# A change to a kernel

A Trainium2 kernel in raw Bass. Each change is traced through the code before it is run; then its result is given, and at the end why.

## The inputs

From the reference program:

~~~python
kernel_name = 'mk_dlrm_tower_d1_rec_r8_c8d6f2'
~~~

The reference program's inputs, by name, type and shape:

~~~text
r_gnn_feature: float32 [1024, 128]
ids: int32 [1024, 33]
tbl_0: float32 [1250, 128]
tbl_1: float32 [1000, 128]
tbl_2: float32 [125000, 128]
tbl_3: float32 [1250, 128]
tbl_4: float32 [1000, 128]
tbl_5: float32 [1250, 128]
tbl_6: float32 [1000, 128]
tbl_7: float32 [1000, 128]
tbl_8: float32 [12500, 128]
tbl_9: float32 [1000, 128]
tbl_10: float32 [1250, 128]
tbl_11: float32 [1000, 128]
tbl_12: float32 [1250, 128]
tbl_13: float32 [1250, 128]
tbl_14: float32 [1250, 128]
tbl_15: float32 [1000, 128]
tbl_16: float32 [1250, 128]
tbl_17: float32 [1250, 128]
tbl_18: float32 [12500, 128]
tbl_19: float32 [1000, 128]
tbl_20: float32 [1250, 128]
tbl_21: float32 [1000, 128]
tbl_22: float32 [1000, 128]
tbl_23: float32 [12500, 128]
tbl_24: float32 [1250, 128]
tbl_25: float32 [1250, 128]
tbl_26: float32 [12500, 128]
tbl_27: float32 [12500, 128]
tbl_28: float32 [1000, 128]
tbl_29: float32 [1000, 128]
tbl_30: float32 [1000, 128]
tbl_31: float32 [12500, 128]
tbl_32: float32 [12500, 128]
W_top1: float32 [384, 512]
b_top1: float32 [512]
W_top2: float32 [512, 256]
b_top2: float32 [256]
W_top3: float32 [256, 1]
L0_rec_attn_W: float32 [128, 128]
L0_rec_attn_b: float32 [128]
~~~

## The kernel

This version passes the check below. Parts that the changes do not touch are left out, as marked.

~~~python
import concourse.bass as bass
from concourse import mybir
from contextlib import ExitStack
BATCH, FIELDS, DIM, GNN = 1024, 33, 128, 128
VOCAB = [1250, 1000, 125000, 1250, 1000, 1250, 1000, 1000, 12500, 1000, 1250, 1000, 1250, 1250, 1250, 1000, 1250,
         1250, 12500, 1000, 1250, 1000, 1000, 12500, 1250, 1250, 12500, 12500, 1000, 1000, 1000, 12500, 12500]
HIDDEN1, HIDDEN2 = 512, 256
def dlrm_tower_kernel(nc, gnn_t, ids, tables, w_top1, b_top1, w_top2, b_top2, w_top3, attn_w_t, attn_b, out):
    fp32, fp32r, int32, uint32 = mybir.dt.float32, mybir.dt.float32r, mybir.dt.int32, mybir.dt.uint32
    ALU, ACT, AX = mybir.AluOpType, mybir.ActivationFunctionType, mybir.AxisListType
    P = 128
    TILES = BATCH // P
    SHIFTS = (FIELDS - 1) // 2
    PAIRS = SHIFTS * FIELDS
    HALF = PAIRS // 2
    WRAPPED = FIELDS + SHIFTS
    GROUPS, QUADS = 4, P // 4
    ITERS = QUADS // 2
    ROWS = 2 * GROUPS
    UNITS = ROWS // 2
    FINAL = 16
    FSTEPS = P // FINAL
    CHUNK = FINAL // 2
    EVEN = FIELDS + 1
    PARTS = 3 * FIELDS
    TGROUPS = (FIELDS + 3) // 4
    SPLIT = UNITS - 1
    LOW_PART_STEPS = 3
    LOW_FIELDS = FIELDS // LOW_PART_STEPS
    STEP_SLOTS = 8
    U_WEIGHTS, U_FINAL, U_NEXT = 2, 3, 3 + FSTEPS
    GATHERS = FIELDS // U_NEXT
    assert GATHERS * U_NEXT == FIELDS and U_NEXT + 2 + LOW_PART_STEPS == ITERS and U_FINAL == 3
    low_scratch = nc.dram_tensor("low_scratch", (BATCH, FIELDS, DIM), fp32).ap()
    raw_scratch = nc.dram_tensor("raw_scratch", (BATCH, FIELDS, DIM), fp32).ap()
    with ExitStack() as ctx:
        def sb(name, shape, dt=fp32):
            return ctx.enter_context(nc.sbuf_tensor(name, shape, dt))
        def sem(name):
            return ctx.enter_context(nc.semaphore(name))
# ... lines 41 to 44 left out
        inner = sb("inner", [P, UNITS, 2, PAIRS])
        inner_high = sb("inner_high", [P, SPLIT, 2, PAIRS], fp32r)
        inner_low = sb("inner_low", [P, SPLIT, 2, PAIRS], fp32r)
        fm = sb("fm", [P, 2, GROUPS, PAIRS])
        gnn = sb("gnn", [P, BATCH])
        gnn_col = sb("gnn_col", [P, 2, GROUPS, QUADS])
# ... lines 51 to 53 left out
        weights_t = sb("weights_t", [P, EVEN, P], fp32r)
        field_parts = sb("field_parts", [P, 2, CHUNK, DIM], fp32r)
        weighted = sb("weighted", [P, FINAL, FIELDS])
        attn_out = sb("attn_out", [P, BATCH])
        ident = sb("ident", [P, P])
        attn_w = sb("attn_w", [P, GNN])
# ... lines 60 to 62 left out
        w1 = sb("w1", [P, 3, HIDDEN1])
        w2 = sb("w2", [P, HIDDEN1 // P, HIDDEN2])
        w3 = sb("w3", [P, HIDDEN2 // P])
        b1 = sb("b1", [P, HIDDEN1 // P])
        b2 = sb("b2", [P, HIDDEN2 // P])
        neg_max = sb("neg_max", [P, 2])
        total = sb("total", [P, 2])
        result = sb("result", [1, BATCH])
        h1 = fields[:, :, :, :].rearrange("p a b f -> p (a b f)")[:, 0:4 * BATCH].rearrange("p (m b) -> p m b", m=4)
        h2 = rows[:, :, :].rearrange("p f d -> p (f d)")[:, 0:2 * BATCH].rearrange("p (m b) -> p m b", m=2)
        main_psum = ctx.enter_context(nc.psum_tensor("main_psum", [P, 2, 2, 512], fp32))
        scores_psum = ctx.enter_context(nc.psum_tensor("scores_psum", [P, 2, 512], fp32))
        side_psum = ctx.enter_context(nc.psum_tensor("side_psum", [P, 2, 512], fp32))
# ... lines 76 to 81 left out
        LOW_STORES = (2 * 16, 16)
        parts_loaded = [sem(f"parts_loaded{c}") for c in range(2)]
# ... lines 84 to 88 left out
        full_ready = sem("full_ready")
        staged = sem("staged")
        high_made = sem("high_made")
        split_ready = sem("split_ready")
        attn_w_split = sem("attn_w_split")
        main_done = sem("main_done")
        relu_done = sem("relu_done")
        gnn_col_cleared = sem("gnn_col_cleared")
        gnn_col_ready = sem("gnn_col_ready")
        scored = sem("scored")
# ... lines 99 to 104 left out
        weights_copied = sem("weights_copied")
        final_filled = sem("final_filled")
        final_multiplied = sem("final_multiplied")
        final_summed = sem("final_summed")
        ONE = 1
# ... lines 110 to 115 left out
        layer_filled = sem("layer_filled")
        layer_copied = sem("layer_copied")
        waits_passed = sem("waits_passed")
        SOFTMAX_STEPS = 4
        TOWER_COLUMNS = [slice(0, BATCH // 2), slice(BATCH // 2, BATCH - P), slice(BATCH - P, BATCH)]
        TOWER_BANKS = (HIDDEN1 + HIDDEN2) // P + 1
        step_banks = (side_psum, scores_psum)
        def last_slot(slot):
            if slot < 2:
                return field_parts[:, slot, :, :]
            buffer, at = ((inner_high, slot - 2) if slot < 5 else (inner_low, slot - 5))
            flat = buffer[:, :, :, :].rearrange("p u r q -> p (u r q)")
            return flat[:, CHUNK * DIM * at:CHUNK * DIM * (at + 1)].rearrange("p (b d) -> p b d", d=DIM)
        def wait(eng, semaphore, value):
            if not isinstance(value, int) or value > 0:
                eng.wait_ge(semaphore, value)
        def wait_apart(eng, *waits):
            for semaphore, value in waits:
                eng.wait_ge(semaphore, value)
                eng.sem_inc(waits_passed, 1)
        block = ctx.enter_context(nc.Block())
        @block.sync
        def _(sp):
# ... lines 139 to 158 left out
            def tile(T, has_prev, has_next):
                if has_next:
                    load_index(T + 1)
                if has_prev:
                    load_parts(T - 1)
                if has_next:
                    store_rows(T + 1)
# ... lines 166 to 179 left out
            T = TILES - 1
# ... lines 181 to 185 left out
            for chunk in range(2 * FSTEPS):
# ... lines 187 to 189 left out
                for part, source in enumerate((raw_scratch, low_scratch, raw_scratch)):
                    src = source[P * T + CHUNK * chunk:P * T + CHUNK * (chunk + 1), :, :]
                    dst = last_slot(slot)[part * FIELDS:(part + 1) * FIELDS, :, :].bitcast(fp32)
                    sp.dma_start(dst, src.rearrange("b j d -> j b d")).then_inc(last_parts_loaded[slot], 16)
            sp.wait_ge(layer_copied, TOWER_BANKS * len(TOWER_COLUMNS))
            sp.dma_start(out.rearrange("b o -> o b"), result[:, :]).then_inc(stored, 16)
            sp.wait_ge(stored, 16)
        @block.gpsimd
        def _(pool):
            def gather(T, f):
# ... lines 200 to 204 left out
                nc.gpsimd.indirect_dma_start(
                    out=rows[:, f, :], out_offset=None, in_=tables[f],
                    in_offset=bass.IndirectOffsetOnAxis(ap=index[:, f:f + 1], axis=0)).then_inc(gathered, 16)
            def set_column(T, u, s, first=False):
                t = 2 * u + s
                before = QUADS - 2 + s if first else t - 2
                if not first or s == 0 and not (isinstance(T, int) and T == 0):
                    wait_apart(pool, (scored, ITERS * T + (0 if first else u)))
                nc.gpsimd.tensor_copy(gnn_col[:, s, :, bass.ds(before, 1)].rearrange("p g o -> p (g o)"),
                                      zeros[:, :]).then_inc(gnn_col_cleared, 1)
                nc.gpsimd.tensor_copy(gnn_col[:, s, :, bass.ds(t, 1)].rearrange("p g o -> p (g o)"),
                                      gnn[:, bass.ts(T, P)].rearrange("p (g t) -> p g t", g=GROUPS)
                                      [:, :, bass.ds(t, 1)].rearrange("p g o -> p (g o)")).then_inc(gnn_col_ready, 1)
            def tile(T, has_next):
                for u in range(U_NEXT):
                    for s in range(2):
                        set_column(T, u, s, u == 0)
                    if has_next:
                        for f in range(GATHERS * u, GATHERS * (u + 1)):
                            gather(T + 1, f)
                with pool.Fori(U_NEXT, ITERS) as u:
                    for s in range(2):
                        set_column(T, u, s)
            for f in range(FIELDS):
# ... lines 229 to 241 left out
        def _(dve):
            def wrap_fields(T):
                dve.wait_ge(fields_copied, TGROUPS * (T + 1))
                f = fields[:, bass.ds(T % 2, 1), :, :].rearrange("p o b f -> p (o b) f")
                nc.vector.tensor_copy(f[:, :, FIELDS:WRAPPED], f[:, :, 0:SHIFTS]).then_inc(fields_wrapped, 1)
                dve.wait_ge(fields_wrapped, T + 1)
            def product(T, u, n):
                t = 2 * u + n // 2
                it = ITERS * T + u
                if not (isinstance(it, int) and it == 0):
                    if n == 0:
                        dve.wait_ge(main_done, ROWS * (it - 1) + 2)
                    else:
                        dve.wait_ge(split_ready, SPLIT * (it - 1) + n)
                start = (T % 2) * (P * WRAPPED) + (GROUPS // 2 * (n % 2) * QUADS + t) * WRAPPED
                row = 2 * P * WRAPPED
                left = bass.AP(fields, start, [[row, P], [QUADS * WRAPPED, 2], [0, SHIFTS], [1, FIELDS]])
                right = bass.AP(fields, start + 1, [[row, P], [QUADS * WRAPPED, 2], [1, SHIFTS], [1, FIELDS]])
                nc.vector.tensor_tensor(inner[:, n, :, :].rearrange("p r (k i) -> p r k i", k=SHIFTS), left, right,
                                        ALU.mult).then_inc(staged if n else full_ready, 1)
            def remainder(T, u, n):
                it = ITERS * T + u
                dve.wait_ge(high_made, SPLIT * it + n)
                nc.vector.tensor_tensor(inner_low[:, n - 1, :, :], inner[:, n, :, :],
                                        inner_high[:, n - 1, :, :].bitcast(fp32), ALU.subtract).then_inc(split_ready, 1)
            def iteration(T, u, after=None, between=()):
                steps = dict(enumerate(between))
                product(T, u, 0)
                for n in range(1, UNITS):
                    if steps.get(n - 1):
                        steps[n - 1]()
                    remainder(T, u, n)
                    if after:
                        product(*after, n)
            def make_low(T, third):
                n = LOW_PART_STEPS * T + third
                part = rows[:, LOW_FIELDS * third:LOW_FIELDS * (third + 1), :]
                to = low[:, third % 2, :, :]
                wait(dve, low_stored[third % 2], LOW_STORES[third % 2] * T + (16 if third == 2 else 0))
                nc.vector.tensor_scalar(to.bitcast(uint32), part.bitcast(uint32), 0xFFFFF000, None,
                                        ALU.bitwise_and).then_inc(low_masked, 1)
                dve.wait_ge(low_masked, n + 1)
                nc.vector.tensor_tensor(to, part, to, ALU.subtract).then_inc(low_made, 1)
            square = weights[:, 0:FIELDS * WRAPPED].rearrange("p (i j) -> p i j", j=WRAPPED)
            def softmax_max(T):
                dve.wait_ge(scored, ITERS * (T + 1))
                nc.vector.tensor_reduce(neg_max[:, 0:1], scores_psum[:, :, 0:HALF], AX.XY, ALU.max).then_inc(max_ready, 1)
                dve.wait_ge(max_ready, T + 1)
                nc.vector.tensor_scalar(neg_max[:, 1:2], neg_max[:, 0:1], -1.0, None, ALU.mult).then_inc(neg_max_ready, 1)
            def softmax_norm(T):
                dve.wait_ge(exp_done, T + 1)
# ... lines 293 to 308 left out
            def final(T, k, banks=side_psum):
                step = FSTEPS * T + k
                dve.wait_ge(final_filled, step + 1 + ONE)
                dve.wait_ge(final_summed, step + ONE)
                f = fields[:, bass.ds(T % 2, 1), bass.ds(FINAL * k, FINAL), 0:FIELDS].rearrange(
                    "p o (c b) f -> p (o c) b f", c=2)
                nc.vector.tensor_tensor(
                    weighted[:, :, :].rearrange("p (c b) f -> p c b f", c=2),
                    banks[:, :, 0:CHUNK * EVEN].rearrange("p c (b f) -> p c b f", f=EVEN)[:, :, :, 0:FIELDS],
                    f, ALU.mult).then_inc(final_multiplied, 1)
                dve.wait_ge(final_multiplied, step + 1 + ONE)
                nc.vector.tensor_reduce(attn_out[:, bass.ds(P * T + FINAL * k, FINAL)], weighted[:, :, :], AX.X,
                                        ALU.add).then_inc(final_summed, 1)
            def tile(T, has_prev, has_next):
# ... lines 323 to 328 left out
                    iteration(T, 1, (T, 2))
                    iteration(T, 2, (T, 3))
                iteration(T, U_FINAL, (T, U_FINAL + 1))
                with dve.Fori(U_FINAL + 1, U_NEXT + 1) as u:
                    iteration(T, u, (T, u + 1),
                              (None, None, lambda: final(T - 1, u - (U_FINAL + 1))) if has_prev else ())
                if has_prev:
                    wait_apart(dve, (weights_filled, TGROUPS * T))
                if has_next:
                    wait_apart(dve, (gathered, 16 * FIELDS * (T + 2)))
                for third in range(LOW_PART_STEPS):
                    u = U_NEXT + 1 + third
                    iteration(T, u, (T, u + 1), (lambda: make_low(T + 1, third),) if has_next else ())
                if has_next:
                    iteration(T, ITERS - 1, (T + 1, 0), (lambda: wrap_fields(T + 1),))
                else:
                    iteration(T, ITERS - 1)
            dve.sem_inc(final_multiplied, ONE)
            dve.sem_inc(final_summed, ONE)
            nc.vector.memset(weights[:, :], 0.0)
            nc.vector.memset(weights_t[:, :, :].bitcast(fp32), 0.0).then_inc(buffers_cleared, 1)
            dve.wait_ge(consts_loaded, 48)
            nc.vector.tensor_copy(attn_w_high[:, :], attn_w[:, :]).then_inc(attn_w_split, 1)
# ... lines 352 to 357 left out
            for third in range(LOW_PART_STEPS):
                make_low(0, third)
            wrap_fields(0)
            for n in range(1, UNITS):
                product(0, 0, n)
            tile(0, False, True)
            with dve.Fori(1, TILES - 1) as T:
# ... lines 365 to 373 left out
        def _(act):
            def relu(T, u, b):
                n = P * T + ROWS * u + b
                s, g = b // GROUPS, b % GROUPS
                act.wait_ge(main_done, n + 1)
                if b == 0:
                    wait(act, scored, ITERS * T + u)
                nc.scalar.activation(fm[:, s, g, :].rearrange("p (c h) -> p c h", c=2), main_psum[:, b % 2, :, 0:HALF],
                                     ACT.Relu, bias=attn_bias[:, 0:1]).then_inc(relu_done, 1)
            def exponentials(T):
                act.wait_ge(neg_max_ready, T + 1)
                at = weights[:, :].rearrange("p (i w) -> p w i", w=WRAPPED + 1)[:, 1:1 + SHIFTS, :]
                nc.scalar.activation(at.rearrange("p (c k) i -> p c k i", c=2),
                                     scores_psum[:, :, 0:HALF].rearrange("p c (k i) -> p c k i", i=FIELDS),
                                     ACT.Exp, bias=neg_max[:, 1:2], accum_out=total[:, 0:1]).then_inc(exp_done, 1)
# ... lines 389 to 394 left out
            def copy_fields(T, m):
# ... lines 396 to 398 left out
                nc.scalar.activation(f, side_psum[:, m % 2, 0:n * P].rearrange("p (f b) -> p f b", b=P),
                                     ACT.Copy).then_inc(fields_copied, 1)
            def high(T, u, n):
                it = ITERS * T + u
                act.wait_ge(staged, SPLIT * it + n)
                if not (isinstance(it, int) and it == 0):
                    act.wait_ge(main_done, ROWS * (it - 1) + 2 * (n + 1))
                nc.scalar.activation(inner_high[:, n - 1, :, :], inner[:, n, :, :], ACT.Copy).then_inc(high_made, 1)
            def iteration(T, u, after=None, also=None):
                for b in range(ROWS):
                    relu(T, u, b)
                    if after and b % 2 == 1 and b // 2 >= 1:
                        high(*after, b // 2)
                    if also:
                        also(b)
                if also:
                    also(ROWS)
            def tile(T, has_prev, has_next):
                def after_scores(b):
                    if b == GROUPS:
                        exponentials(T - 1)
                iteration(T, 0, (T, 1), after_scores if has_prev else None)
                iteration(T, 1, (T, 2))
                iteration(T, U_WEIGHTS, (T, U_WEIGHTS + 1), (lambda m: copy_weights(T - 1, m)) if has_prev else None)
                with act.Fori(U_FINAL, U_NEXT) as u:
                    iteration(T, u, (T, u + 1))
                if has_prev:
                    act.wait_ge(final_multiplied, FSTEPS * T + ONE)
                iteration(T, U_NEXT, (T, U_NEXT + 1), (lambda m: copy_fields(T + 1, m)) if has_next else None)
                with act.Fori(U_NEXT + 1, ITERS - 1) as u:
                    iteration(T, u, (T, u + 1))
                iteration(T, ITERS - 1, (T + 1, 0) if has_next else None)
            def tower(part, bank):
                cols = TOWER_COLUMNS[part]
                width = cols.stop - cols.start
                jobs = [(h1[:, m, cols], b1[:, m:m + 1]) for m in range(HIDDEN1 // P)]
                jobs += [(h2[:, m, cols], b2[:, m:m + 1]) for m in range(HIDDEN2 // P)]
                for to, bias in jobs:
                    act.wait_ge(layer_filled, bank + 1)
                    nc.scalar.activation(to, main_psum[:, bank % 2, 0, 0:width], ACT.Relu,
                                         bias=bias).then_inc(layer_copied, 1)
                    bank += 1
                act.wait_ge(layer_filled, bank + 1)
                nc.scalar.activation(result[0:1, cols], main_psum[0:1, bank % 2, 0, 0:width],
                                     ACT.Copy).then_inc(layer_copied, 1)
                return bank + 1
            for m in range(TGROUPS):
                copy_fields(0, m)
            act.wait_ge(consts_loaded, 48)
            act.wait_ge(buffers_cleared, 1)
            for n in range(1, UNITS):
                high(0, 0, n)
            tile(0, False, True)
            with act.Fori(1, TILES - 1) as T:
                tile(T, True, True)
            tile(TILES - 1, True, False)
            exponentials(TILES - 1)
            act.wait_ge(tower_loaded, 80)
            bank = tower(0, 0)
            for m in range(TGROUPS):
                copy_weights(TILES - 1, m)
            bank = tower(1, bank)
            tower(2, bank)
        @block.tensor
        def _(pe):
            def main(T, u, b):
                n = P * T + ROWS * u + b
                unit, row = b // 2, b % 2
                if row == 0:
                    it = ITERS * T + u
                    if unit == 0:
                        pe.wait_ge(full_ready, it + 1)
                    else:
                        pe.wait_ge(split_ready, SPLIT * it + unit)
                wait(pe, relu_done, n - 1)
                for c in range(2):
                    half = slice(c * HALF, (c + 1) * HALF)
                    if unit == 0:
                        passes = [(attn_w, inner[:, 0, row, half])]
                    else:
                        high, low_ = inner_high[:, unit - 1, row, half], inner_low[:, unit - 1, row, half]
                        passes = [(attn_w_high, high), (attn_w_low, high), (attn_w_high, low_)]
                    for i, (w, x) in enumerate(passes):
                        last = nc.tensor.matmul(main_psum[:, b % 2, c, 0:HALF], w[:, :], x, start=i == 0,
                                                stop=i == len(passes) - 1)
                last.then_inc(main_done, 1)
            def score(T, u, start=False, stop=False):
                it = ITERS * T + u
                pe.wait_ge(relu_done, ROWS * (it + 1))
                pe.wait_ge(gnn_col_ready, 2 * (it + 1))
                if start:
                    wait(pe, exp_done, T)
                for s in range(2):
                    for c in range(2):
                        for g in range(GROUPS):
                            last = nc.tensor.matmul(
                                scores_psum[QUADS * g:QUADS * (g + 1), c, 0:HALF], gnn_col[:, s, g, :],
                                fm[:, s, g, c * HALF:(c + 1) * HALF], start=start and s == 0, stop=stop and s == 1)
                last.then_inc(scored, 1)
            def transpose_weights(T, m):
                if m == 0:
                    pe.wait_ge(parts_ready, T + 1)
                    pe.wait_ge(fields_copied, TGROUPS * (TILES if isinstance(T, int) else T + 2))
                elif m >= 2:
                    pe.wait_ge(weights_copied, TGROUPS * T + m - 1)
                for i in range(4 * m, min(4 * m + 4, FIELDS)):
                    last = nc.tensor.transpose(side_psum[0:PARTS, m % 2, (i - 4 * m) * P:(i - 4 * m + 1) * P],
                                               weight_parts[:, i, :].bitcast(fp32), ident[:, :])
                last.then_inc(weights_filled, 1)
            def transpose_fields(T, m):
                if m == 0:
                    pe.wait_ge(gathered, 16 * FIELDS * (T + 1))
                    if not (isinstance(T, int) and T <= 1):
                        pe.wait_ge(final_multiplied, FSTEPS * (T - 1) + ONE)
                    else:
                        wait(pe, fields_copied, TGROUPS * T)
                elif m >= 2:
                    pe.wait_ge(fields_copied, TGROUPS * T + m - 1)
                for f in range(4 * m, min(4 * m + 4, FIELDS)):
                    last = nc.tensor.transpose(side_psum[:, m % 2, (f - 4 * m) * P:(f - 4 * m + 1) * P],
                                               rows[:, f, :], ident[:, :])
                last.then_inc(fields_filled, 1)
            def final(T, k):
                step = FSTEPS * T + k
                pe.wait_ge(weights_copied, TGROUPS * (T + 1))
                pe.wait_ge(final_multiplied, step + ONE)
                for c in range(2):
                    pe.wait_ge(parts_loaded[c], 48 * (step + 1))
                    for b in range(CHUNK):
                        at = weights_t[0:PARTS, :, bass.ds(FINAL * k + CHUNK * c + b, 1)].rearrange("p i o -> p (i o)")
                        last = nc.tensor.matmul(side_psum[:, c, EVEN * b:EVEN * (b + 1)],
                                                field_parts[0:PARTS, c, b, :], at, start=True, stop=True)
                last.then_inc(final_filled, 1)
            def last_final(k):
                step = FSTEPS * (TILES - 1) + k
                pe.wait_ge(final_multiplied, step - 1 + ONE)
                for c in range(2):
                    chunk = 2 * k + c
                    pe.wait_ge(last_parts_loaded[chunk % STEP_SLOTS], 48 * (chunk // STEP_SLOTS + 1))
                    for b in range(CHUNK):
                        last = nc.tensor.matmul(step_banks[k % 2][:, c, EVEN * b:EVEN * (b + 1)],
                                                last_slot(chunk % STEP_SLOTS)[0:PARTS, b, :],
                                                weights_t[0:PARTS, :, CHUNK * chunk + b], start=True, stop=True)
                last.then_inc(final_filled, 1)
            def iteration(T, u, also=None, step=None):
                for b in range(ROWS):
                    main(T, u, b)
                    if b == 0:
                        score(T, u - 1, start=isinstance(u, int) and u == 1)
                    if also:
                        also(b)
                    if b == GROUPS and step is not None:
                        final(T - 1, step)
                if also:
                    also(ROWS)
            def tile(T, has_prev, has_next):
                for b in range(ROWS):
                    main(T, 0, b)
                    if b == 0 and has_prev:
                        score(T - 1, ITERS - 1, stop=True)
                iteration(T, 1)
                iteration(T, U_WEIGHTS, (lambda m: transpose_weights(T - 1, m)) if has_prev else None)
                with pe.Fori(U_FINAL, U_NEXT) as u:
                    iteration(T, u, step=u - U_FINAL if has_prev else None)
                iteration(T, U_NEXT, (lambda m: transpose_fields(T + 1, m)) if has_next else None)
                with pe.Fori(U_NEXT + 1, ITERS) as u:
                    iteration(T, u)
            pe.sem_inc(final_filled, ONE)
            pe.wait_ge(ident_made, 1)
            for m in range(TGROUPS):
# ... lines 569 to 572 left out
            with pe.Fori(1, TILES - 1) as T:
                tile(T, True, True)
            tile(TILES - 1, True, False)
            score(TILES - 1, ITERS - 1, stop=True)
            def tower(part, bank):
                cols = TOWER_COLUMNS[part]
                width = cols.stop - cols.start
                layers = [[(w1[:, 0, m * P:(m + 1) * P], gnn[:, cols]), (w1[:, 1, m * P:(m + 1) * P], attn_out[:, cols])]
                          for m in range(HIDDEN1 // P)]
                layers += [[(w2[:, k, m * P:(m + 1) * P], h1[:, k, cols]) for k in range(HIDDEN1 // P)]
                           for m in range(HIDDEN2 // P)]
                layers += [[(w3[:, k:k + 1], h2[:, k, cols]) for k in range(HIDDEN2 // P)]]
                for job, terms in enumerate(layers):
                    if job in (HIDDEN1 // P, HIDDEN1 // P + HIDDEN2 // P):
                        pe.wait_ge(layer_copied, bank)
                    else:
                        wait(pe, layer_copied, bank - 1)
                    outputs = 1 if job == len(layers) - 1 else P
                    for i, (w, x) in enumerate(terms):
                        last = nc.tensor.matmul(main_psum[0:outputs, bank % 2, 0, 0:width], w, x, start=i == 0,
                                                stop=i == len(terms) - 1)
                    last.then_inc(layer_filled, 1)
                    bank += 1
                return bank
            pe.wait_ge(tower_loaded, 80)
            pe.wait_ge(w1_summed, 1)
            pe.wait_ge(relu_done, BATCH)
            pe.wait_ge(final_summed, FSTEPS * (TILES - 1) + ONE)
            bank = tower(0, 0)
            for m in range(TGROUPS):
                transpose_weights(TILES - 1, m)
            pe.wait_ge(weights_copied, TGROUPS * TILES)
            for k in range(FSTEPS // 2):
                last_final(k)
            bank = tower(1, bank)
            for k in range(FSTEPS // 2, FSTEPS):
                last_final(k)
            pe.wait_ge(final_summed, FSTEPS * TILES + ONE)
            tower(2, bank)
def kernel(**inputs):
    import numpy as np
    import concourse.bacc as bacc
# ... lines 615 to 617 left out
    def dram(name, array):
        array = np.ascontiguousarray(array)
        arrays[name] = array
        return nc.dram_tensor(name, array.shape, mybir.dt.from_np(array.dtype), kind="ExternalInput").ap()
    def columns(vector):
        return np.asarray(vector).reshape(-1, 128).T
    out = nc.dram_tensor("out", (BATCH, 1), mybir.dt.float32, kind="ExternalOutput").ap()
# ... lines 625 to 640 left out
~~~

## The check

Each version is built for the chip and then run in the instruction-level simulator with its race detector on. The run must end, and the outputs must be finite and agree with the reference within bounds. A version can fail by a data race, a semaphore race, a deadlock, NaN or inf, wrong values, a read of memory that it has not written, or a refusal by the build. The simulator fills memory that was never written with NaN and refuses most reads of bytes that still belong to an earlier tile.

## Change 1, to the kernel above

~~~diff
--- before.py
+++ after.py
@@ -28,9 +28,15 @@
     LOW_PART_STEPS = 3
     LOW_FIELDS = FIELDS // LOW_PART_STEPS
     STEP_SLOTS = 8
-    U_WEIGHTS, U_FINAL, U_NEXT = 2, 3, 3 + FSTEPS
-    GATHERS = FIELDS // U_NEXT
-    assert GATHERS * U_NEXT == FIELDS and U_NEXT + 2 + LOW_PART_STEPS == ITERS and U_FINAL == 3
+    U_WEIGHTS, U_FINAL, U_NEXT = 2, 3, 12
+    U_LOOKUPS = 11
+    GATHERS = FIELDS // U_LOOKUPS
+    SPLIT = UNITS // 2
+    FULL = UNITS - SPLIT
+    LOW_PART_STEPS = 3
+    LOW_FIELDS = FIELDS // LOW_PART_STEPS
+    STEP_SLOTS = 6
+    assert GATHERS * U_LOOKUPS == FIELDS and U_NEXT + 1 + LOW_PART_STEPS == ITERS and U_FINAL + FSTEPS < U_NEXT
     low_scratch = nc.dram_tensor("low_scratch", (BATCH, FIELDS, DIM), fp32).ap()
     raw_scratch = nc.dram_tensor("raw_scratch", (BATCH, FIELDS, DIM), fp32).ap()
     with ExitStack() as ctx:
@@ -118,12 +124,15 @@
         waits_passed = sem("waits_passed")
         SOFTMAX_STEPS = 4
         TOWER_COLUMNS = [slice(0, BATCH // 2), slice(BATCH // 2, BATCH - P), slice(BATCH - P, BATCH)]
-        TOWER_BANKS = (HIDDEN1 + HIDDEN2) // P + 1
+        TOWER_JOBS = [(cols, layer, m) for cols in TOWER_COLUMNS
+                      for layer, outputs in enumerate((HIDDEN1 // P, HIDDEN2 // P, 1)) for m in range(outputs)]
+        TOWER_LAST = len(TOWER_JOBS) * 2 // 3
+        TOWER_EARLY = HIDDEN1 // P
         step_banks = (side_psum, scores_psum)
         def last_slot(slot):
             if slot < 2:
                 return field_parts[:, slot, :, :]
-            buffer, at = ((inner_high, slot - 2) if slot < 5 else (inner_low, slot - 5))
+            buffer, at = ((inner_high, slot - 2) if slot < 4 else (inner_low, slot - 4))
             flat = buffer[:, :, :, :].rearrange("p u r q -> p (u r q)")
             return flat[:, CHUNK * DIM * at:CHUNK * DIM * (at + 1)].rearrange("p (b d) -> p b d", d=DIM)
         def wait(eng, semaphore, value):
@@ -191,7 +200,7 @@
                     src = source[P * T + CHUNK * chunk:P * T + CHUNK * (chunk + 1), :, :]
                     dst = last_slot(slot)[part * FIELDS:(part + 1) * FIELDS, :, :].bitcast(fp32)
                     sp.dma_start(dst, src.rearrange("b j d -> j b d")).then_inc(last_parts_loaded[slot], 16)
-            sp.wait_ge(layer_copied, TOWER_BANKS * len(TOWER_COLUMNS))
+            sp.wait_ge(layer_copied, len(TOWER_JOBS))
             sp.dma_start(out.rearrange("b o -> o b"), result[:, :]).then_inc(stored, 16)
             sp.wait_ge(stored, 16)
         @block.gpsimd
@@ -208,21 +217,21 @@
             def set_column(T, u, s, first=False):
                 t = 2 * u + s
                 before = QUADS - 2 + s if first else t - 2
-                if not first or s == 0 and not (isinstance(T, int) and T == 0):
-                    wait_apart(pool, (scored, ITERS * T + (0 if first else u)))
+                if not first or not (isinstance(T, int) and T == 0):
+                    wait_apart(pool, (scored, 2 * (ITERS * T + u) + s - 1))
                 nc.gpsimd.tensor_copy(gnn_col[:, s, :, bass.ds(before, 1)].rearrange("p g o -> p (g o)"),
                                       zeros[:, :]).then_inc(gnn_col_cleared, 1)
                 nc.gpsimd.tensor_copy(gnn_col[:, s, :, bass.ds(t, 1)].rearrange("p g o -> p (g o)"),
                                       gnn[:, bass.ts(T, P)].rearrange("p (g t) -> p g t", g=GROUPS)
                                       [:, :, bass.ds(t, 1)].rearrange("p g o -> p (g o)")).then_inc(gnn_col_ready, 1)
             def tile(T, has_next):
-                for u in range(U_NEXT):
+                for u in range(U_LOOKUPS):
                     for s in range(2):
                         set_column(T, u, s, u == 0)
                     if has_next:
                         for f in range(GATHERS * u, GATHERS * (u + 1)):
                             gather(T + 1, f)
-                with pool.Fori(U_NEXT, ITERS) as u:
+                with pool.Fori(U_LOOKUPS, ITERS) as u:
                     for s in range(2):
                         set_column(T, u, s)
             for f in range(FIELDS):
@@ -249,30 +258,32 @@
                 t = 2 * u + n // 2
                 it = ITERS * T + u
                 if not (isinstance(it, int) and it == 0):
-                    if n == 0:
-                        dve.wait_ge(main_done, ROWS * (it - 1) + 2)
+                    if n % 2 == 0:
+                        dve.wait_ge(main_done, ROWS * (it - 1) + 2 * (n + 1))
                     else:
-                        dve.wait_ge(split_ready, SPLIT * (it - 1) + n)
+                        dve.wait_ge(split_ready, SPLIT * (it - 1) + n // 2 + 1)
                 start = (T % 2) * (P * WRAPPED) + (GROUPS // 2 * (n % 2) * QUADS + t) * WRAPPED
                 row = 2 * P * WRAPPED
                 left = bass.AP(fields, start, [[row, P], [QUADS * WRAPPED, 2], [0, SHIFTS], [1, FIELDS]])
                 right = bass.AP(fields, start + 1, [[row, P], [QUADS * WRAPPED, 2], [1, SHIFTS], [1, FIELDS]])
                 nc.vector.tensor_tensor(inner[:, n, :, :].rearrange("p r (k i) -> p r k i", k=SHIFTS), left, right,
-                                        ALU.mult).then_inc(staged if n else full_ready, 1)
+                                        ALU.mult).then_inc(staged if n % 2 else full_ready, 1)
             def remainder(T, u, n):
                 it = ITERS * T + u
-                dve.wait_ge(high_made, SPLIT * it + n)
-                nc.vector.tensor_tensor(inner_low[:, n - 1, :, :], inner[:, n, :, :],
-                                        inner_high[:, n - 1, :, :].bitcast(fp32), ALU.subtract).then_inc(split_ready, 1)
+                dve.wait_ge(high_made, SPLIT * it + n // 2 + 1)
+                nc.vector.tensor_tensor(inner_low[:, n // 2, :, :], inner[:, n, :, :],
+                                        inner_high[:, n // 2, :, :].bitcast(fp32), ALU.subtract).then_inc(split_ready, 1)
             def iteration(T, u, after=None, between=()):
                 steps = dict(enumerate(between))
-                product(T, u, 0)
-                for n in range(1, UNITS):
-                    if steps.get(n - 1):
-                        steps[n - 1]()
-                    remainder(T, u, n)
-                    if after:
-                        product(*after, n)
+                for n in range(UNITS):
+                    if n % 2 == 0:
+                        product(T, u, n)
+                    else:
+                        remainder(T, u, n)
+                        if after:
+                            product(*after, n)
+                    if steps.get(n):
+                        steps[n]()
             def make_low(T, third):
                 n = LOW_PART_STEPS * T + third
                 part = rows[:, LOW_FIELDS * third:LOW_FIELDS * (third + 1), :]
@@ -284,7 +295,7 @@
                 nc.vector.tensor_tensor(to, part, to, ALU.subtract).then_inc(low_made, 1)
             square = weights[:, 0:FIELDS * WRAPPED].rearrange("p (i j) -> p i j", j=WRAPPED)
             def softmax_max(T):
-                dve.wait_ge(scored, ITERS * (T + 1))
+                dve.wait_ge(scored, QUADS * (T + 1))
                 nc.vector.tensor_reduce(neg_max[:, 0:1], scores_psum[:, :, 0:HALF], AX.XY, ALU.max).then_inc(max_ready, 1)
                 dve.wait_ge(max_ready, T + 1)
                 nc.vector.tensor_scalar(neg_max[:, 1:2], neg_max[:, 0:1], -1.0, None, ALU.mult).then_inc(neg_max_ready, 1)
@@ -329,20 +340,22 @@
                     iteration(T, 1, (T, 2))
                     iteration(T, 2, (T, 3))
                 iteration(T, U_FINAL, (T, U_FINAL + 1))
-                with dve.Fori(U_FINAL + 1, U_NEXT + 1) as u:
-                    iteration(T, u, (T, u + 1),
-                              (None, None, lambda: final(T - 1, u - (U_FINAL + 1))) if has_prev else ())
+                iteration(T, U_FINAL + 1, (T, U_FINAL + 2))
+                with dve.Fori(U_FINAL + 2, U_NEXT + 1) as u:
+                    iteration(T, u, (T, u + 1), (lambda: final(T - 1, u - (U_FINAL + 2)),) if has_prev else ())
                 if has_prev:
                     wait_apart(dve, (weights_filled, TGROUPS * T))
                 if has_next:
                     wait_apart(dve, (gathered, 16 * FIELDS * (T + 2)))
                 for third in range(LOW_PART_STEPS):
                     u = U_NEXT + 1 + third
-                    iteration(T, u, (T, u + 1), (lambda: make_low(T + 1, third),) if has_next else ())
-                if has_next:
-                    iteration(T, ITERS - 1, (T + 1, 0), (lambda: wrap_fields(T + 1),))
-                else:
-                    iteration(T, ITERS - 1)
+                    low_step = lambda: make_low(T + 1, third)
+                    if u < ITERS - 1:
+                        iteration(T, u, (T, u + 1), (low_step,) if has_next else ())
+                    elif has_next:
+                        iteration(T, u, (T + 1, 0), (lambda: wrap_fields(T + 1), None, low_step))
+                    else:
+                        iteration(T, u)
             dve.sem_inc(final_multiplied, ONE)
             dve.sem_inc(final_summed, ONE)
             nc.vector.memset(weights[:, :], 0.0)
@@ -358,7 +371,7 @@
             for third in range(LOW_PART_STEPS):
                 make_low(0, third)
             wrap_fields(0)
-            for n in range(1, UNITS):
+            for n in (1, 3):
                 product(0, 0, n)
             tile(0, False, True)
             with dve.Fori(1, TILES - 1) as T:
@@ -376,8 +389,8 @@
                 n = P * T + ROWS * u + b
                 s, g = b // GROUPS, b % GROUPS
                 act.wait_ge(main_done, n + 1)
-                if b == 0:
-                    wait(act, scored, ITERS * T + u)
+                if g == 0:
+                    wait(act, scored, 2 * (ITERS * T + u) + s - 1)
                 nc.scalar.activation(fm[:, s, g, :].rearrange("p (c h) -> p c h", c=2), main_psum[:, b % 2, :, 0:HALF],
                                      ACT.Relu, bias=attn_bias[:, 0:1]).then_inc(relu_done, 1)
             def exponentials(T):
@@ -400,14 +413,14 @@
                                      ACT.Copy).then_inc(fields_copied, 1)
             def high(T, u, n):
                 it = ITERS * T + u
-                act.wait_ge(staged, SPLIT * it + n)
+                act.wait_ge(staged, SPLIT * it + n // 2 + 1)
                 if not (isinstance(it, int) and it == 0):
                     act.wait_ge(main_done, ROWS * (it - 1) + 2 * (n + 1))
-                nc.scalar.activation(inner_high[:, n - 1, :, :], inner[:, n, :, :], ACT.Copy).then_inc(high_made, 1)
+                nc.scalar.activation(inner_high[:, n // 2, :, :], inner[:, n, :, :], ACT.Copy).then_inc(high_made, 1)
             def iteration(T, u, after=None, also=None):
                 for b in range(ROWS):
                     relu(T, u, b)
-                    if after and b % 2 == 1 and b // 2 >= 1:
+                    if after and b % 4 == 3:
                         high(*after, b // 2)
                     if also:
                         also(b)
@@ -428,25 +441,22 @@
                 with act.Fori(U_NEXT + 1, ITERS - 1) as u:
                     iteration(T, u, (T, u + 1))
                 iteration(T, ITERS - 1, (T + 1, 0) if has_next else None)
-            def tower(part, bank):
-                cols = TOWER_COLUMNS[part]
+            def tower(job):
+                cols, layer, m = TOWER_JOBS[job]
                 width = cols.stop - cols.start
-                jobs = [(h1[:, m, cols], b1[:, m:m + 1]) for m in range(HIDDEN1 // P)]
-                jobs += [(h2[:, m, cols], b2[:, m:m + 1]) for m in range(HIDDEN2 // P)]
-                for to, bias in jobs:
-                    act.wait_ge(layer_filled, bank + 1)
-                    nc.scalar.activation(to, main_psum[:, bank % 2, 0, 0:width], ACT.Relu,
-                                         bias=bias).then_inc(layer_copied, 1)
-                    bank += 1
-                act.wait_ge(layer_filled, bank + 1)
-                nc.scalar.activation(result[0:1, cols], main_psum[0:1, bank % 2, 0, 0:width],
-                                     ACT.Copy).then_inc(layer_copied, 1)
-                return bank + 1
+                act.wait_ge(layer_filled, job + 1)
+                if layer == 2:
+                    nc.scalar.activation(result[0:1, cols], main_psum[0:1, job % 2, 0, 0:width],
+                                         ACT.Copy).then_inc(layer_copied, 1)
+                else:
+                    to, bias = ((h1, b1), (h2, b2))[layer]
+                    nc.scalar.activation(to[:, m, cols], main_psum[:, job % 2, 0, 0:width], ACT.Relu,
+                                         bias=bias[:, m:m + 1]).then_inc(layer_copied, 1)
             for m in range(TGROUPS):
                 copy_fields(0, m)
             act.wait_ge(consts_loaded, 48)
             act.wait_ge(buffers_cleared, 1)
-            for n in range(1, UNITS):
+            for n in (1, 3):
                 high(0, 0, n)
             tile(0, False, True)
             with act.Fori(1, TILES - 1) as T:
@@ -454,11 +464,12 @@
             tile(TILES - 1, True, False)
             exponentials(TILES - 1)
             act.wait_ge(tower_loaded, 80)
-            bank = tower(0, 0)
+            for job in range(TOWER_EARLY):
+                tower(job)
             for m in range(TGROUPS):
                 copy_weights(TILES - 1, m)
-            bank = tower(1, bank)
-            tower(2, bank)
+            for job in range(TOWER_EARLY, len(TOWER_JOBS)):
+                tower(job)
         @block.tensor
         def _(pe):
             def main(T, u, b):
@@ -466,34 +477,32 @@
                 unit, row = b // 2, b % 2
                 if row == 0:
                     it = ITERS * T + u
-                    if unit == 0:
-                        pe.wait_ge(full_ready, it + 1)
+                    if unit % 2 == 0:
+                        pe.wait_ge(full_ready, FULL * it + unit // 2 + 1)
                     else:
-                        pe.wait_ge(split_ready, SPLIT * it + unit)
+                        pe.wait_ge(split_ready, SPLIT * it + unit // 2 + 1)
                 wait(pe, relu_done, n - 1)
                 for c in range(2):
                     half = slice(c * HALF, (c + 1) * HALF)
-                    if unit == 0:
+                    if unit % 2 == 0:
                         passes = [(attn_w, inner[:, 0, row, half])]
                     else:
-                        high, low_ = inner_high[:, unit - 1, row, half], inner_low[:, unit - 1, row, half]
+                        high, low_ = inner_high[:, unit // 2, row, half], inner_low[:, unit // 2, row, half]
                         passes = [(attn_w_high, high), (attn_w_low, high), (attn_w_high, low_)]
                     for i, (w, x) in enumerate(passes):
                         last = nc.tensor.matmul(main_psum[:, b % 2, c, 0:HALF], w[:, :], x, start=i == 0,
                                                 stop=i == len(passes) - 1)
                 last.then_inc(main_done, 1)
-            def score(T, u, start=False, stop=False):
-                it = ITERS * T + u
-                pe.wait_ge(relu_done, ROWS * (it + 1))
-                pe.wait_ge(gnn_col_ready, 2 * (it + 1))
+            def score(T, u, s, start=False, stop=False):
+                q = 2 * (ITERS * T + u) + s
+                pe.wait_ge(relu_done, GROUPS * (q + 1))
+                pe.wait_ge(gnn_col_ready, q + 1)
                 if start:
                     wait(pe, exp_done, T)
-                for s in range(2):
-                    for c in range(2):
-                        for g in range(GROUPS):
-                            last = nc.tensor.matmul(
-                                scores_psum[QUADS * g:QUADS * (g + 1), c, 0:HALF], gnn_col[:, s, g, :],
-                                fm[:, s, g, c * HALF:(c + 1) * HALF], start=start and s == 0, stop=stop and s == 1)
+                for c in range(2):
+                    for g in range(GROUPS):
+                        last = nc.tensor.matmul(scores_psum[QUADS * g:QUADS * (g + 1), c, 0:HALF], gnn_col[:, s, g, :],
+                                                fm[:, s, g, c * HALF:(c + 1) * HALF], start=start, stop=stop)
                 last.then_inc(scored, 1)
             def transpose_weights(T, m):
                 if m == 0:
@@ -518,17 +527,18 @@
                     last = nc.tensor.transpose(side_psum[:, m % 2, (f - 4 * m) * P:(f - 4 * m + 1) * P],
                                                rows[:, f, :], ident[:, :])
                 last.then_inc(fields_filled, 1)
-            def final(T, k):
+            def final(T, k, c):
                 step = FSTEPS * T + k
-                pe.wait_ge(weights_copied, TGROUPS * (T + 1))
-                pe.wait_ge(final_multiplied, step + ONE)
-                for c in range(2):
-                    pe.wait_ge(parts_loaded[c], 48 * (step + 1))
-                    for b in range(CHUNK):
-                        at = weights_t[0:PARTS, :, bass.ds(FINAL * k + CHUNK * c + b, 1)].rearrange("p i o -> p (i o)")
-                        last = nc.tensor.matmul(side_psum[:, c, EVEN * b:EVEN * (b + 1)],
-                                                field_parts[0:PARTS, c, b, :], at, start=True, stop=True)
-                last.then_inc(final_filled, 1)
+                if c == 0:
+                    pe.wait_ge(weights_copied, TGROUPS * (T + 1))
+                    pe.wait_ge(final_multiplied, step + ONE)
+                pe.wait_ge(parts_loaded[c], 48 * (step + 1))
+                for b in range(CHUNK):
+                    at = weights_t[0:PARTS, :, bass.ds(FINAL * k + CHUNK * c + b, 1)].rearrange("p i o -> p (i o)")
+                    last = nc.tensor.matmul(side_psum[:, c, EVEN * b:EVEN * (b + 1)],
+                                            field_parts[0:PARTS, c, b, :], at, start=True, stop=True)
+                if c == 1:
+                    last.then_inc(final_filled, 1)
             def last_final(k):
                 step = FSTEPS * (TILES - 1) + k
                 pe.wait_ge(final_multiplied, step - 1 + ONE)
@@ -540,29 +550,30 @@
                                                 last_slot(chunk % STEP_SLOTS)[0:PARTS, b, :],
                                                 weights_t[0:PARTS, :, CHUNK * chunk + b], start=True, stop=True)
                 last.then_inc(final_filled, 1)
-            def iteration(T, u, also=None, step=None):
+            def iteration(T, u, before=None, also=None, step=None):
                 for b in range(ROWS):
                     main(T, u, b)
-                    if b == 0:
-                        score(T, u - 1, start=isinstance(u, int) and u == 1)
+                    if b == 1 and before:
+                        score(*before, 1, stop=isinstance(u, int) and u == 0)
+                    if b == GROUPS + 1:
+                        score(T, u, 0, start=isinstance(u, int) and u == 0)
                     if also:
                         also(b)
-                    if b == GROUPS and step is not None:
-                        final(T - 1, step)
+                    if b % GROUPS == GROUPS - 1 and step is not None:
+                        final(T - 1, step, b // GROUPS)
                 if also:
                     also(ROWS)
             def tile(T, has_prev, has_next):
-                for b in range(ROWS):
-                    main(T, 0, b)
-                    if b == 0 and has_prev:
-                        score(T - 1, ITERS - 1, stop=True)
-                iteration(T, 1)
-                iteration(T, U_WEIGHTS, (lambda m: transpose_weights(T - 1, m)) if has_prev else None)
-                with pe.Fori(U_FINAL, U_NEXT) as u:
-                    iteration(T, u, step=u - U_FINAL if has_prev else None)
-                iteration(T, U_NEXT, (lambda m: transpose_fields(T + 1, m)) if has_next else None)
+                iteration(T, 0, (T - 1, ITERS - 1) if has_prev else None)
+                iteration(T, 1, (T, 0))
+                iteration(T, U_WEIGHTS, (T, U_WEIGHTS - 1), (lambda m: transpose_weights(T - 1, m)) if has_prev else None)
+                with pe.Fori(U_FINAL, U_FINAL + FSTEPS) as u:
+                    iteration(T, u, (T, u - 1), step=u - U_FINAL if has_prev else None)
+                for u in range(U_FINAL + FSTEPS, U_NEXT):
+                    iteration(T, u, (T, u - 1))
+                iteration(T, U_NEXT, (T, U_NEXT - 1), (lambda m: transpose_fields(T + 1, m)) if has_next else None)
                 with pe.Fori(U_NEXT + 1, ITERS) as u:
-                    iteration(T, u)
+                    iteration(T, u, (T, u - 1))
             pe.sem_inc(final_filled, ONE)
             pe.wait_ge(ident_made, 1)
             for m in range(TGROUPS):
@@ -573,42 +584,44 @@
             with pe.Fori(1, TILES - 1) as T:
                 tile(T, True, True)
             tile(TILES - 1, True, False)
-            score(TILES - 1, ITERS - 1, stop=True)
-            def tower(part, bank):
-                cols = TOWER_COLUMNS[part]
-                width = cols.stop - cols.start
-                layers = [[(w1[:, 0, m * P:(m + 1) * P], gnn[:, cols]), (w1[:, 1, m * P:(m + 1) * P], attn_out[:, cols])]
-                          for m in range(HIDDEN1 // P)]
-                layers += [[(w2[:, k, m * P:(m + 1) * P], h1[:, k, cols]) for k in range(HIDDEN1 // P)]
-                           for m in range(HIDDEN2 // P)]
-                layers += [[(w3[:, k:k + 1], h2[:, k, cols]) for k in range(HIDDEN2 // P)]]
-                for job, terms in enumerate(layers):
-                    if job in (HIDDEN1 // P, HIDDEN1 // P + HIDDEN2 // P):
-                        pe.wait_ge(layer_copied, bank)
-                    else:
-                        wait(pe, layer_copied, bank - 1)
-                    outputs = 1 if job == len(layers) - 1 else P
-                    for i, (w, x) in enumerate(terms):
-                        last = nc.tensor.matmul(main_psum[0:outputs, bank % 2, 0, 0:width], w, x, start=i == 0,
-                                                stop=i == len(terms) - 1)
-                    last.then_inc(layer_filled, 1)
-                    bank += 1
-                return bank
+            score(TILES - 1, ITERS - 1, 1, stop=True)
+            def tower(job):
+                cols, layer, m = TOWER_JOBS[job]
+                if layer == 0:
+                    terms = [(w1[:, 0, m * P:(m + 1) * P], gnn[:, cols]), (w1[:, 1, m * P:(m + 1) * P], attn_out[:, cols])]
+                elif layer == 1:
+                    terms = [(w2[:, k, m * P:(m + 1) * P], h1[:, k, cols]) for k in range(HIDDEN1 // P)]
+                else:
+                    terms = [(w3[:, k:k + 1], h2[:, k, cols]) for k in range(HIDDEN2 // P)]
+                if layer > 0 and m == 0:
+                    pe.wait_ge(layer_copied, job)
+                else:
+                    wait(pe, layer_copied, job - 1)
+                outputs = 1 if layer == 2 else P
+                for i, (w, x) in enumerate(terms):
+                    last = nc.tensor.matmul(main_psum[0:outputs, job % 2, 0, 0:cols.stop - cols.start], w, x,
+                                            start=i == 0, stop=i == len(terms) - 1)
+                last.then_inc(layer_filled, 1)
             pe.wait_ge(tower_loaded, 80)
             pe.wait_ge(w1_summed, 1)
             pe.wait_ge(relu_done, BATCH)
             pe.wait_ge(final_summed, FSTEPS * (TILES - 1) + ONE)
-            bank = tower(0, 0)
+            for job in range(TOWER_EARLY):
+                tower(job)
             for m in range(TGROUPS):
                 transpose_weights(TILES - 1, m)
             pe.wait_ge(weights_copied, TGROUPS * TILES)
-            for k in range(FSTEPS // 2):
+            job = TOWER_EARLY
+            for k in range(FSTEPS):
                 last_final(k)
-            bank = tower(1, bank)
-            for k in range(FSTEPS // 2, FSTEPS):
-                last_final(k)
+                if job < TOWER_LAST:
+                    tower(job)
+                    job += 1
+            for job in range(job, TOWER_LAST):
+                tower(job)
             pe.wait_ge(final_summed, FSTEPS * TILES + ONE)
-            tower(2, bank)
+            for job in range(TOWER_LAST, len(TOWER_JOBS)):
+                tower(job)
 def kernel(**inputs):
     import numpy as np
     import concourse.bacc as bacc
~~~

### Trace

1. The hunks, in order.
 - Constants: U_NEXT 11 to 12, new U_LOOKUPS = 11, SPLIT 3 to 2, new FULL = 2, STEP_SLOTS 8 to 6, new assert. `inner_high` and `inner_low` shrink to two units.
 - Tower constants: `TOWER_JOBS`, `TOWER_LAST`, `TOWER_EARLY`; `last_slot` boundary moves to 4; sync waits `layer_copied` for `len(TOWER_JOBS)`.
 - Pool: `set_column` waits `scored` at twice the granularity; the lookup loop uses U_LOOKUPS.
 - Vector: `product`, `remainder`, `iteration` treat even units as full fp32 and odd units as split; `softmax_max`, the `final` schedule, the low steps and the prologue move.
 - Scalar: `relu` waits per s, `high` runs at b = 3 and 7, tower runs per job.
 - Tensor: `main` parity, `score` per s, `final` per c, `iteration` and tower rebuilt.

2. Constants. SHIFTS = 16, PAIRS = 528, HALF = 264, ROWS = 8, UNITS = 4, ITERS = 16, FSTEPS = 8. The assert gives 3*11 = 33, 12+1+3 = 16 and 3+8 = 11 < 12, so it holds. `inner_high` holds 2*2*528 = 2112 words per partition, and two slots of 1024 need 2048, so slots 2,3 and 4,5 fit. SBUF use falls.

3. Do the split counts agree? `staged` gets two increments per iteration (n = 1, 3), and `high` waits 2*it + 1 and 2*it + 2. `high_made` and `split_ready` match in the same way. `full_ready` gets two (n = 0, 2), and `main` waits 2*it + 1 for unit 0 and 2*it + 2 for unit 2. The prologue makes products 1 and 3 only; iteration 0 makes 0 and 2. These counts close.

4. Score granularity. With q = 2*it + s, `score` waits `relu_done` 4*(q+1). Relu for s waits `scored` at q-1, meaning scores 0..q-2 are done, the last of which read `fm[:, s]`. At it = 1, s = 0 the value is 1, and at s = 1 it is 2. The pool's wait is also q-1, for `gnn_col[:, s]`. PE issues score(it, 0) after main b = 5 and score(it, 1) after main b = 1 of the next iteration. Main b = 5 needs `relu_done` 8*it + 4, exactly what the score needs, so no cycle appears. `softmax_max` waits 32*(T+1), the full count.

5. Could the first score of a tile stall on `exp_done`? It comes after main b = 5, while exponentials(T-1) follow relu b = 4. Relu 4 needs main 4, which needs product 2 of iteration 0. The Vector softmax step list is in the left-out part of tile; it is not guessed at. The printed maximum needs only the score after main b = 1.

6. Final steps. PE runs k = 0..7 at u = 3..10, with c = 0 after b = 3 and c = 1 after b = 7. Vector runs them at u = 5..12 after product 0. For k = 1, PE at u = 4, b = 3 waits for multiplication k = 0 in Vector iteration 5. Its product 0 needs only `main_done` of u = 4, b = 1, already issued; remainder 3 of u = 4 needs high after relu 7 of u = 3, also reachable. Middle trip k = 4 has the same offset, and k = 7 at Vector u = 12 precedes nothing PE lacks. `transpose_fields` at u = 12 waits for all eight multiplications. No deadlock follows from printed lines.

7. Which bytes does each unit of `main` read? The Vector engine writes `inner[:, n, :, :]` for n = 0..3. Odd units read `inner_high[:, unit // 2]` and `inner_low[:, unit // 2]`, written at `n // 2`: unit 1 uses index 0, unit 3 uses index 1. Even units read `passes = [(attn_w, inner[:, 0, row, half])]`. For unit 0 this is right. For unit 2 (b = 4, 5) the index is still 0, although product 2 wrote `inner[:, 2]`. Thus rows b = 4, 5 take the products of unit 0, and `inner[:, 2]` is never read. By itself this would give wrong scores in a quarter of the rows.

8. Is the extra read of `inner[:, 0]` ordered against its next write? Product(0, 1, 0) has it = 1 and n = 0, so its wait is `main_done` >= 8*0 + 2 = 2, meaning mains b = 0 and 1 are complete. Mains b = 4 and 5 of iteration 0 complete only at `main_done` 5 and 6. Earlier Vector waits in iteration 0 are `high_made` 1 and 2 (prologue highs that wait only for `staged`) and `split_ready` 1 and 2, its own remainders. None implies main b = 4 has read its operand. In the other direction, main b = 4 waits `full_ready` 2, met by product 2 of iteration 0, and `relu_done` 3. Neither orders it after or before product(0, 1, 0), which is the third `full_ready` increment.

9. Later trips: at it = 17, product 0 waits `main_done` 8*16 + 2 = 130, while the reads by b = 4, 5 of it = 16 finish at 133 and 134. Remainder 3 of it = 16 waits for high(16, 3), issued after relu 7 of it = 15, so that reaches only mains of it = 15. The last iteration has no successor product, but every earlier one leaves the pair open. Vector and Tensor are separate engines ordered only by semaphores, as the Trainium skill's big-picture page says. It is a write against a read of the same SBUF bytes with nothing between.

10. Tower. There are 21 jobs, TOWER_LAST = 14, TOWER_EARLY = 4. Both engines take them in the same order; PE waits `layer_copied` job-1 for the two banks, and the full job count at each layer's start. Eight last-final steps interleave jobs 4..11, then 12 and 13. `h1` and `h2` overlay buffers are written by column range as before; last_final uses side and score banks, while towers use main_psum. No earlier fault arises here.

11. Weighing: wrong values from unit 2 would appear only in the output comparison. The unordered pair on `inner[:, 0]` arises already between iterations 0 and 1 and exists on every schedule, so the race detector should meet it during the run. The forecast is a data race first, with wrong values behind it.

Verdict before the run: it fails with a data race (chance of passing: 2 in 100).

### Result

The version failed with a data race.

~~~text
RaceCondition: Single-core race (core 0)
READ(inner) without proper synchronization with prior op WRITE(inner) which is DVE instruction #21, but this READ is only synchronized with DVE instructions through #18.
Prior Instruction I-1288 : DVE TensorTensor wait:S[main_done]>=2 out=[dt.float32@inner_set:[[4224, 128], [1, 1056]]] in=[dt.float32@fields_set+98:[[12544, 128], [1568, 2], [0, 16], [1, 33]], dt.float32@fields_set+99:[[12544, 128], [1568, 2], [1, 16], [1, 33]]] op=AluOpType.mult  update:S[full_ready]++1
Current Instruction I-3900 :  PE Matmult wait:S[relu_done]>=3 out=[dt.float32@main_psum_set:[[2048, 128], [1, 264]]] in=[dt.float32@inner_set:[[4224, 128], [1, 264]], dt.float32@attn_w_set:[[128, 128], [1, 128]]] start_tensor_calc=True stop_tensor_calc=True tile_size=(128, 128) tile_position=(0, 0) 
~~~

## Trying a fix

Steps 7 and 8 found this fault: I-1288, product(0, 1, 0), waits `main_done` 2 and writes `inner`, while I-3900, a PE matmul waiting `relu_done` 3, reads index 0 for unit 2. The read must use index `unit`.

~~~diff
--- before.py
+++ after.py
@@ -486,5 +486,5 @@
                     half = slice(c * HALF, (c + 1) * HALF)
                     if unit % 2 == 0:
-                        passes = [(attn_w, inner[:, 0, row, half])]
+                        passes = [(attn_w, inner[:, unit, row, half])]
                     else:
                         high, low_ = inner_high[:, unit // 2, row, half], inner_low[:, unit // 2, row, half]
~~~

Unit 2 now reads the bytes whose product gave `full_ready` 2*it + 2, and the next product 2 waits `main_done` 8*(it-1) + 6, after mains 4 and 5. Unit 0 keeps its wait of 8*(it-1) + 2. No count or space changes. The remaining risk is a second fault hidden in left-out lines, such as the softmax steps or the waits before the last slots are loaded; the printed counts close. Chance of passing: 88 in 100.

The patched version passed the check.

The pass confirms that index `unit` removes the race and lets the outputs agree with the reference; the patched version was not run on a chip. The patch cures the fault: it adds no wait and gives up no part of the change. No other printed place carries the slip, since the odd units' buffers are already indexed by `unit // 2`. Left-out lines were tested only as part of the whole.

## Why change 1 failed

The deciding rule is in the Trainium skill's big-picture page: engines synchronize only through semaphores, and unsynced concurrent access to the same memory is a real hazard.

Before the change only unit 0 took the branch with index 0, and the next write of its buffer waited for both mains that read it. On a chip the failing version would be wrong even with lucky timing, since b = 4 and 5 would still multiply unit 0's products (not run).

The trace in hindsight. The data race that the forecast put first is what the run reported. Steps 7 and 8 decided it and hold.

Step 10 is false where it says "the full job count at each layer's start". The code is `if layer > 0 and m == 0`, so the starts of layer 0 at jobs 7 and 14 wait for only 6 and 13.

Step 5 left the softmax placement open because it rests on lines left out of `tile`. The patched version's pass settles that doubt, and the counts of steps 3, 4 and 6, for the simulator only.

To carry over. When a branch that served one unit is widened to several, check every fixed index inside it. For each buffer it still names, compare the last read with the semaphore value that releases the next write.
